# A change to a kernel

A Trainium2 kernel in Tile for eight cores. Each change is traced through the code before it is run; then its result is given, and at the end why.

## The reference

~~~python
import numpy as np
import jax
import jax.numpy as jnp
def _softmax(x, axis=-1):
    return jax.nn.softmax(x, axis=axis)
def _gelu(x):
    return jax.nn.gelu(x, approximate=True)
def _silu(x):
    return jax.nn.silu(x)
def _sigmoid(x):
    return jax.nn.sigmoid(x)
def _layernorm(x, axis=-1, eps=1e-05):
    m = jnp.mean(x, axis=axis, keepdims=True)
    v = jnp.var(x, axis=axis, keepdims=True)
    return (x - m) / jnp.sqrt(v + eps)
def _scatter_add(tgt, idx, src, axis=0):
    return tgt.at[idx].add(src)
def _segment_sum(src, seg, n):
    return jax.ops.segment_sum(src, seg, n)
kernel_name = 'mk_xattn_ffn_d1_seqx_r8_9f8753'
def setup_float32(seed: int=0):
    np.random.seed(seed)
    _w = jnp.asarray
    def _rec_inputs():
        import jax
        import jax.numpy as jnp
        _rk = jax.random.key(0)
        x = -0.0003929 + 0.9999 * jax.random.normal(jax.random.fold_in(_rk, 1), (8, 256, 128), jnp.float32)
        _lenS = 256 - jax.random.randint(jax.random.fold_in(_rk, 7), (8,), 0, max(1, 256 // 4) + 1, jnp.int32)
        _lenS2 = 1601 - jax.random.randint(jax.random.fold_in(_rk, 8), (8,), 0, max(1, 1601 // 4) + 1, jnp.int32)
        _ctx_512P = jax.random.normal(jax.random.fold_in(_rk, 11), (8, 16, 64), jnp.float32)
        _ctx_512c = jax.random.dirichlet(jax.random.fold_in(_rk, 511), 0.3 * jnp.ones((16,), jnp.float32), (8, 1601))
        _ctx_512t = jnp.einsum('bsk,bkd->bsd', _ctx_512c, _ctx_512P)
        _ctx_512t = _ctx_512t * jax.lax.rsqrt(jnp.mean(jnp.square(_ctx_512t)) + 1e-12) * 0.953939
        ctx_512 = 4.13588e-05 + 0.999923 * (_ctx_512t + 0.3 * jax.random.normal(jax.random.fold_in(_rk, 611), (8, 1601, 64), jnp.float32))
        return (x, ctx_512)
    x, ctx_512 = _rec_inputs()
    def _L0_xattn_setup():
        import jax, jax.numpy as jnp
        import numpy as np
        B, LQ, LK = (8, 256, 256)
        QD, KD, VD = (128, 64, 64)
        key = jax.random.key(0)
        ks = jax.random.split(key, 9)
        s = 0.02
        return {'query': jax.random.normal(ks[0], (B, LQ, QD), jnp.float32), 'key': jax.random.normal(ks[1], (B, LK, KD), jnp.float32), 'value': jax.random.normal(ks[2], (B, LK, VD), jnp.float32), 'Wq': jax.random.normal(ks[3], (QD, QD), jnp.float32) * s, 'bq': jnp.zeros((QD,), jnp.float32), 'Wk': jax.random.normal(ks[4], (KD, QD), jnp.float32) * s, 'bk': jnp.zeros((QD,), jnp.float32), 'Wv': jax.random.normal(ks[5], (VD, QD), jnp.float32) * s, 'bv': jnp.zeros((QD,), jnp.float32)}
    _L0_xattn_all = _L0_xattn_setup()
    _L0_xattn_in = {k: v for k, v in _L0_xattn_all.items() if k in ('Wq', 'bq', 'Wk', 'bk', 'Wv', 'bv')}
    del _L0_xattn_all
    def _L0_ffn_setup():
        import jax, jax.numpy as jnp
        import numpy as np
        D, H, O, E, TOPK = (128, 512, 128, 8, 2)
        B, S = (4, 128)
        key = jax.random.key(0)
        ks = jax.random.split(key, 12)
        std = 0.02
        return {'hidden_states': jax.random.normal(ks[0], (B, S, D), dtype=jnp.float32), 'norm_weight': jnp.ones((D,), dtype=jnp.float32), 'router_w': jax.random.normal(ks[1], (E, D), dtype=jnp.float32) * std, 'sw1': jax.random.normal(ks[2], (D, H), dtype=jnp.float32) * (1.0 / np.sqrt(D)), 'sb1': jnp.zeros((H,), dtype=jnp.float32), 'sw2': jax.random.normal(ks[3], (H, O), dtype=jnp.float32) * (1.0 / np.sqrt(H)), 'sb2': jnp.zeros((O,), dtype=jnp.float32), 'ew1': jax.random.normal(ks[4], (E, D, H), dtype=jnp.float32) * (1.0 / np.sqrt(D)), 'eb1': jnp.zeros((E, H), dtype=jnp.float32), 'ew2': jax.random.normal(ks[5], (E, H, O), dtype=jnp.float32) * (1.0 / np.sqrt(H)), 'eb2': jnp.zeros((E, O), dtype=jnp.float32)}
    _L0_ffn_all = _L0_ffn_setup()
    _L0_ffn_in = {k: v for k, v in _L0_ffn_all.items() if k in ('norm_weight', 'router_w', 'sw1', 'sb1', 'sw2', 'sb2', 'ew1', 'eb1', 'ew2', 'eb2')}
    del _L0_ffn_all
    return {'x': x, 'ctx_512': ctx_512, 'L0_xattn_Wq': _L0_xattn_in['Wq'], 'L0_xattn_bq': _L0_xattn_in['bq'], 'L0_xattn_Wk': _L0_xattn_in['Wk'], 'L0_xattn_bk': _L0_xattn_in['bk'], 'L0_xattn_Wv': _L0_xattn_in['Wv'], 'L0_xattn_bv': _L0_xattn_in['bv'], 'L0_ffn_norm_weight': _L0_ffn_in['norm_weight'], 'L0_ffn_router_w': _L0_ffn_in['router_w'], 'L0_ffn_sw1': _L0_ffn_in['sw1'], 'L0_ffn_sb1': _L0_ffn_in['sb1'], 'L0_ffn_sw2': _L0_ffn_in['sw2'], 'L0_ffn_sb2': _L0_ffn_in['sb2'], 'L0_ffn_ew1': _L0_ffn_in['ew1'], 'L0_ffn_eb1': _L0_ffn_in['eb1'], 'L0_ffn_ew2': _L0_ffn_in['ew2'], 'L0_ffn_eb2': _L0_ffn_in['eb2']}
def reference_float32(x, ctx_512, L0_xattn_Wq, L0_xattn_bq, L0_xattn_Wk, L0_xattn_bk, L0_xattn_Wv, L0_xattn_bv, L0_ffn_norm_weight, L0_ffn_router_w, L0_ffn_sw1, L0_ffn_sb1, L0_ffn_sw2, L0_ffn_sb2, L0_ffn_ew1, L0_ffn_eb1, L0_ffn_ew2, L0_ffn_eb2):
    import jax
    import jax.numpy as jnp
    def _L0_xattn_ref(query, key, value, Wq, bq, Wk, bk, Wv, bv):
        import jax, jax.numpy as jnp
        import numpy as np
        B, LQ, LK = (8, 256, 256)
        QD, KD, VD = (128, 64, 64)
        q = jnp.einsum('bld,de->ble', query, Wq) + bq
        k = jnp.einsum('bld,de->ble', key, Wk) + bk
        v = jnp.einsum('bld,de->ble', value, Wv) + bv
        scores = jnp.einsum('bqe,bke->bqk', q, k)
        attn = jax.nn.softmax(scores, axis=-1)
        out = jnp.einsum('bqk,bke->bqe', attn, v)
        return out
    def _L0_ffn_ref(hidden_states, norm_weight, router_w, sw1, sb1, sw2, sb2, ew1, eb1, ew2, eb2):
        import jax, jax.numpy as jnp
        import numpy as np
        D, H, O, E, TOPK = (128, 512, 128, 8, 2)
        B, S = (4, 128)
        b, s, d = hidden_states.shape
        var = jnp.mean(jnp.square(hidden_states), axis=-1, keepdims=True)
        normed = hidden_states * jax.lax.rsqrt(var + 1e-08) * norm_weight
        shared = jnp.maximum(normed @ sw1 + sb1, 0.0) @ sw2 + sb2
        flat = normed.reshape(-1, d)
        T = flat.shape[0]
        probs = jax.nn.sigmoid(flat @ router_w.T)
        scores, idx = jax.lax.top_k(probs, TOPK)
        w = scores / (jnp.sum(scores, axis=-1, keepdims=True) + 1e-06)
        comb = jnp.zeros((T, E), dtype=flat.dtype)
        comb = comb.at[jnp.arange(T)[:, None], idx].add(w)
        h = jnp.maximum(jnp.einsum('td,edh->teh', flat, ew1) + eb1[None, :, :], 0.0)
        eo = jnp.einsum('teh,eho->teo', h, ew2) + eb2[None, :, :]
        routed = jnp.einsum('teo,te->to', eo, comb)
        return shared + routed.reshape(b, s, -1)
    x = x + _L0_xattn_ref(_layernorm(x, axis=-1), ctx_512, ctx_512, L0_xattn_Wq, L0_xattn_bq, L0_xattn_Wk, L0_xattn_bk, L0_xattn_Wv, L0_xattn_bv)
    x = x + _L0_ffn_ref(_layernorm(x, axis=-1), L0_ffn_norm_weight, L0_ffn_router_w, L0_ffn_sw1, L0_ffn_sb1, L0_ffn_sw2, L0_ffn_sb2, L0_ffn_ew1, L0_ffn_eb1, L0_ffn_ew2, L0_ffn_eb2)
    return x
_drawn_inputs = setup_float32
def setup_float32(seed=0):
    import zlib
    import numpy as np
    out = dict(_drawn_inputs(seed))
    spreads = {'L0_xattn_bq': (0.0, 0.278),
     'L0_xattn_bk': (0.0, 0.8),
     'L0_xattn_bv': (0.0, 0.1),
     'L0_ffn_norm_weight': (1.0, 0.2),
     'L0_ffn_sb1': (0.0, 0.1),
     'L0_ffn_sb2': (0.0, 0.1),
     'L0_ffn_eb1': (0.0, 0.1),
     'L0_ffn_eb2': (0.0, 0.1)}
    factors = {}
    for name, (base, spread) in spreads.items():
        noise = np.random.default_rng([zlib.crc32(name.encode()), seed]).standard_normal(out[name].shape)
        drawn = base * np.exp(spread * noise) if base else spread * noise
        out[name] = jnp.asarray(drawn.astype(out[name].dtype))
    for name, factor in factors.items():
        out[name] = (out[name] * factor).astype(out[name].dtype)
    return out
def setup_inputs():
    return {k: jnp.asarray(v).astype(jnp.bfloat16) for k, v in setup_float32(0).items()}
def reference(**inputs):
    out = reference_float32(**{k: v.astype(jnp.float32) for k, v in inputs.items()})
    return jax.tree.map(lambda v: v.astype(jnp.bfloat16), out)
~~~

## The kernel

This version passes the check below.

~~~python
import concourse.bass as bass
from concourse import mybir
from concourse.libnrt import (
    PhysicalAddress,
    get_dma_mask_from_physical,
    logical_to_physical_core_id,
)
BF = mybir.dt.bfloat16
F32 = mybir.dt.float32
ALU = mybir.AluOpType
ACT = mybir.ActivationFunctionType
X = mybir.AxisListType.X
LK = 1601
NT = 13
LAST = LK - 12 * 128
def input_shard_spec():
    ax = ("core_a", "core_b", "hbm")
    return {"x": (ax, None, None), "ctx_512": (ax, None, None)}
def kernel(tc, ins, outs):
    nc = tc.nc
    pe, act, dve, pool_e, sp = nc.tensor, nc.scalar, nc.vector, nc.gpsimd, nc.sync
    ins = {k: v[tuple(slice(None) for _ in v.shape)] for k, v in ins.items()}
    out = outs[0][:, :, :]
    x, ctx = ins["x"], ins["ctx_512"]
    ET = mybir.EngineType
    def row(name):
        return ins[name].rearrange("(o f) -> o f", o=1)
    with (
        nc.allow_non_contiguous_dma(reason="small vectors"),
        tc.sbuf_pool(name="sb", bufs=1) as sb,
        tc.sbuf_pool(name="rot", bufs=4) as rot,
        tc.psum_pool(name="psA", bufs=4) as psA,
        tc.psum_pool(name="psB", bufs=3) as psB,
        tc.psum_pool(name="psC", bufs=1) as psC,
        tc.manual_schedule(engines={ET.PE, ET.Activation, ET.DVE, ET.Pool}),
    ):
        x_sb = sb.tile([128, 2, 128], BF, name="x_sb")
        ctx_sb = sb.tile([128, NT, 64], BF, name="ctx_sb")
        wq = sb.tile([128, 128], BF, name="wq")
        wk = sb.tile([64, 128], BF, name="wk")
        bq = sb.tile([128, 1], BF, name="bq")
        wvb = sb.tile([65, 128], BF, name="wvb")
        vec = sb.tile([9, 128], BF, name="vec")
        cb2 = sb.tile([9, 128], BF, name="cb2")
        b1r = sb.tile([9, 512], BF, name="b1r")
        w1s = [sb.tile([128, n, 512], BF, name=f"w1_{k}") for k, n in enumerate((1, 2, 2, 2, 2))]
        w2s = [sb.tile([128, n, 4, 128], BF, name=f"w2_{k}") for k, n in enumerate((1, 2, 2, 2, 2))]
        def load_experts(g):
            if g == 0:
                sp.dma_start(out=w1s[0][:, 0, :], in_=ins["L0_ffn_sw1"])
                sp.dma_start(
                    out=w2s[0][:, 0, :, :], in_=ins["L0_ffn_sw2"].rearrange("(p b) o -> p b o", b=4)
                )
            else:
                es = slice(2 * g - 2, 2 * g)
                sp.dma_start(out=w1s[g][:], in_=ins["L0_ffn_ew1"][es].rearrange("e d h -> d e h"))
                sp.dma_start(
                    out=w2s[g][:], in_=ins["L0_ffn_ew2"][es].rearrange("e (p b) o -> p e b o", b=4)
                )
        act.dma_start(out=wq[:], in_=ins["L0_xattn_Wq"])
        act.preload_act_table_set("natural_log_exp_and_others")
        sp.dma_start(out=x_sb[:], in_=x[0].rearrange("(p i) d -> p i d", i=2))
        sp.dma_start(out=wk[:], in_=ins["L0_xattn_Wk"])
        pool_e.dma_start(
            out=ctx_sb[:, 0:12, :], in_=ctx[0, 0:1536, :].rearrange("(p j) d -> p j d", j=12)
        )
        sp.dma_start(out=bq[:], in_=ins["L0_xattn_bq"].rearrange("(p f) -> p f", f=1))
        sp.dma_start(out=ctx_sb[0:LAST, 12, :], in_=ctx[0, 1536:LK, :])
        sp.dma_start(out=wvb[0:64, :], in_=ins["L0_xattn_Wv"])
        sp.dma_start(out=wvb[64:65, :], in_=row("L0_xattn_bv"))
        sp.dma_start(out=vec[0:8, :], in_=ins["L0_ffn_router_w"])
        sp.dma_start(out=vec[8:9, :], in_=row("L0_ffn_norm_weight"))
        load_experts(1)
        sp.dma_start(out=b1r[0:8, :], in_=ins["L0_ffn_eb1"])
        sp.dma_start(out=b1r[8:9, :], in_=row("L0_ffn_sb1"))
        load_experts(2)
        sp.dma_start(out=cb2[0:8, :], in_=ins["L0_ffn_eb2"])
        sp.dma_start(out=cb2[8:9, :], in_=row("L0_ffn_sb2"))
        load_experts(3)
        load_experts(4)
        load_experts(0)
        ident = sb.tile([128, 128], BF, name="ident")
        identf = sb.tile([128, 128], F32, name="identf")
        ctxT = sb.tile([65, NT * 128], BF, name="ctxT")
        va = sb.tile([128, NT, 129], BF, name="va")
        warm = sb.tile([128, 512], BF, name="warm")
        eps = sb.tile([128, 1], F32, name="eps")
        eps2 = sb.tile([128, 1], F32, name="eps2")
        every = sb.tile([128, 8, 256], BF, name="every")
        comb = sb.tile([128, 2, 9], F32, name="comb")
        r8 = sb.tile([128, 2, 8], F32, name="r8")
        dve.memset(warm[:], 0.0)
        pool_e.memset(ident[:], 0.0)
        pool_e.affine_select(
            out=ident[:], in_=ident[:], compare_op=ALU.not_equal, fill=1.0, base=0,
            pattern=[[-1, 128]], channel_multiplier=1,
        )
        pool_e.memset(ctxT[64:65, :], 1.0)
        dve.memset(eps[:], 1e-5)
        dve.memset(eps2[:], 1e-13)
        dve.memset(va[:, :, 128:129], 1.0)
        pool_e.tensor_copy(identf[:], ident[:])
        pool_e.memset(comb[:, :, 8:9], 1.0)
        pool_e.memset(r8[:], -1.0)
        pool_e.memset(every[:], 0.0)
        wp = psC.tile([128, 512], F32, name="wp", tag="c")
        def warm_up(n, w=512):
            for _ in range(n):
                pe.matmul(wp[:, 0:w], lhsT=warm[:, 0:128], rhs=warm[:, 0:w], start=True, stop=True)
        warm_up(6)
        st = sb.tile([128, 2, 6], F32, name="st")
        mv = sb.tile([128, 2, 2], F32, name="mv")
        rstd = sb.tile([128, 2], F32, name="rstd")
        xn = sb.tile([128, 2, 128], BF, name="xn")
        xnT = sb.tile([128, 256], BF, name="xnT")
        qs = sb.tile([65, 256], BF, name="qs")
        m_sb = sb.tile([128, 65], BF, name="m_sb")
        bqk = sb.tile([65, 1], F32, name="bqk")
        wqkT = sb.tile([128, 192], BF, name="wqkT")
        dve.memset(m_sb[:, 64:65], 0.0)
        dve.memset(bqk[64:65, :], 0.0)
        def qproj(i):
            sl = slice(i * 128, (i + 1) * 128)
            qp = psB.tile([65, 128], F32, name="qp", tag="b")
            pe.matmul(qp[:], lhsT=m_sb[:], rhs=xnT[:, sl], start=True, stop=True)
            if i == 0:
                act.activation(qs[:, sl], qp[:], ACT.Identity, bias=bqk[:])
            else:
                dve.tensor_scalar(qs[:, sl], qp[:], bqk[:], None, op0=ALU.add)
        def ctx_t(a, b, copy):
            tp = psA.tile([64, 1024], BF, name="tp", tag="a")
            for j in range(a, b):
                n = LAST if j == 12 else 128
                pe.transpose(
                    tp[:, (j - a) * 128 : (j - a) * 128 + n], ctx_sb[0:n, j, :], ident[0:n, 0:n]
                )
            w = min(LK, b * 128) - a * 128
            copy(ctxT[0:64, a * 128 : a * 128 + w], tp[:, 0:w])
        for i in range(2):
            dve.bn_stats(out=st[:, i, :], in_=x_sb[:, i, :])
        for i in range(2):
            dve.bn_aggr(out=mv[:, i, :], in_=st[:, i, :])
        act.activation(rstd[:], mv[:, :, 1], ACT.Ln, bias=eps[:])
        act.activation(rstd[:], rstd[:], ACT.Exp, scale=-0.5)
        wp1 = psB.tile([128, 192], BF, name="wp1", tag="b")
        pe.transpose(wp1[:, 0:128], wq[:], ident[:])
        pe.transpose(wp1[:, 128:192], wk[:], ident[0:64, 0:64])
        warm_up(1)
        act.copy(wqkT[:], wp1[:])
        xp = psB.tile([128, 256], BF, name="xp", tag="b")
        for i in range(2):
            dve.tensor_scalar(
                xn[:, i, :], x_sb[:, i, :], mv[:, i, 0:1], rstd[:, i : i + 1],
                op0=ALU.subtract, op1=ALU.mult,
            )
            pe.transpose(xp[:, i * 128 : (i + 1) * 128], xn[:, i, :], ident[:])
        dve.tensor_copy(xnT[:], xp[:])
        mp = psB.tile([128, 65], F32, name="mp", tag="b")
        pe.matmul(mp[:, 0:64], lhsT=wqkT[:, 0:128], rhs=wqkT[:, 128:192], start=True, stop=True)
        pe.matmul(mp[0:64, 64:65], lhsT=wqkT[:, 128:192], rhs=bq[:], start=True, stop=True)
        act.copy(m_sb[:, 0:64], mp[:, 0:64])
        dve.tensor_copy(bqk[0:64, :], mp[0:64, 64:65])
        ctx_t(0, 4, dve.tensor_copy)
        qproj(0)
        ctx_t(4, 8, act.copy)
        qproj(1)
        pT = sb.tile([128, 2, NT, 128], BF, name="pT")
        groups = ((0, 4), (4, 8), (8, 12), (12, 13))
        def exps(i, g):
            a, b = groups[g]
            n0 = LAST if a == 12 else 128
            sp_ = psB.tile([128, 512], F32, name="sp_", tag="b")
            for j in range(a, b):
                n = LAST if j == 12 else 128
                pe.matmul(
                    sp_[0:n, (j - a) * 128 : (j - a + 1) * 128],
                    lhsT=ctxT[:, j * 128 : j * 128 + n], rhs=qs[:, i * 128 : (i + 1) * 128],
                    start=True, stop=True,
                )
            act.activation(
                pT[0:n0, i, a:b, :],
                sp_[0:n0, 0 : 128 * (b - a)].rearrange("p (j q) -> p j q", q=128), ACT.Exp,
            )
        def values(g):
            a, b = groups[g]
            n0 = LAST if a == 12 else 128
            vv = psA.tile([128, 512], F32, name="vv", tag="a")
            for j in range(a, b):
                n = LAST if j == 12 else 128
                pe.matmul(
                    vv[0:n, (j - a) * 128 : (j - a + 1) * 128],
                    lhsT=ctxT[:, j * 128 : j * 128 + n], rhs=wvb[:], start=True, stop=True,
                )
            dve.tensor_copy(
                va[0:n0, a:b, 0:128],
                vv[0:n0, 0 : 128 * (b - a)].rearrange("p (j o) -> p j o", o=128),
            )
        ovs = {}
        def pv(i, g):
            a, b = groups[g]
            if g == 0:
                ovs[i] = psA.tile([128, 129], F32, name="ov", tag="a")
            for j in range(a, b):
                n = LAST if j == 12 else 128
                pe.matmul(
                    ovs[i][:], lhsT=pT[0:n, i, j, :], rhs=va[0:n, j, :],
                    start=(j == 0), stop=(j == 12),
                )
        x2 = sb.tile([128, 2, 128], F32, name="x2")
        rs = sb.tile([128, 2], F32, name="rs")
        xn2 = sb.tile([128, 2, 128], F32, name="xn2")
        st2 = sb.tile([128, 2, 6], F32, name="st2")
        mv2 = sb.tile([128, 2, 2], F32, name="mv2")
        rstd2 = sb.tile([128, 2], F32, name="rstd2")
        vT = sb.tile([128, 9], F32, name="vT")
        hT = sb.tile([128, 256], BF, name="hT")
        hTf = sb.tile([128, 256], F32, name="hTf")
        def residual(i):
            dve.reciprocal(rs[:, i : i + 1], ovs[i][:, 128:129])
            dve.scalar_tensor_tensor(
                x2[:, i, :], ovs[i][:, 0:128], rs[:, i : i + 1], x_sb[:, i, :],
                op0=ALU.mult, op1=ALU.add,
            )
            dve.bn_stats(out=st2[:, i, :], in_=x2[:, i, :])
            dve.bn_aggr(out=mv2[:, i, :], in_=st2[:, i, :])
        def norm(i):
            act.activation(
                rstd2[:, i : i + 1], mv2[:, i, 1:2], ACT.Ln, bias=eps2[:], scale=1.0 + 1e-8
            )
            act.activation(rstd2[:, i : i + 1], rstd2[:, i : i + 1], ACT.Exp, scale=-0.5)
            dve.tensor_scalar(
                xn2[:, i, :], x2[:, i, :], mv2[:, i, 0:1], rstd2[:, i : i + 1],
                op0=ALU.subtract, op1=ALU.mult,
            )
        def normed(i):
            qsl = slice(i * 128, (i + 1) * 128)
            hp = psB.tile([128, 128], F32, name="hp", tag="b")
            pe.transpose(hp[:], xn2[:, i, :], identf[:])
            act.activation(hT[:, qsl], hp[:], ACT.Copy, scale=vT[:, 8:9])
            dve.tensor_scalar(hTf[:, qsl], hp[:], vT[:, 8:9], None, op0=ALU.mult)
        pr = sb.tile([128, 2, 8], F32, name="pr")
        t8 = sb.tile([128, 2, 8], F32, name="t8")
        pm = sb.tile([128, 2, 8], F32, name="pm")
        den = sb.tile([128, 2], F32, name="den")
        cT = sb.tile([9, 256], BF, name="cT")
        def router(i):
            lg = psB.tile([128, 8], F32, name="lg", tag="b")
            pe.matmul(
                lg[:], lhsT=hTf[:, i * 128 : (i + 1) * 128], rhs=vT[:, 0:8], start=True, stop=True
            )
            act.activation(pr[:, i, :], lg[:], ACT.Exp, scale=-1.0)
            yield
            dve.tensor_scalar(pr[:, i, :], pr[:, i, :], 1.0, None, op0=ALU.add)
            yield
            dve.reciprocal(pr[:, i, :], pr[:, i, :])
            yield
            dve.max(out=t8[:, i, :], in_=pr[:, i, :])
            yield
            dve.tensor_copy(r8[:, i, 0:2], t8[:, i, 0:2])
            dve.scalar_tensor_tensor(
                den[:, i : i + 1], t8[:, i, 0:1], 1e-6, t8[:, i, 1:2], op0=ALU.add, op1=ALU.add
            )
            yield
            dve.match_replace(
                out=pm[:, i, :], in_to_replace=r8[:, i, :], in_values=pr[:, i, :], imm_value=-2.0
            )
            dve.reciprocal(den[:, i : i + 1], den[:, i : i + 1])
            yield
            dve.scalar_tensor_tensor(
                comb[:, i, 0:8], pm[:, i, :], 0.0, pr[:, i, :], op0=ALU.is_lt, op1=ALU.mult
            )
            yield
            dve.tensor_scalar(
                comb[:, i, 0:8], comb[:, i, 0:8], den[:, i : i + 1], None, op0=ALU.mult
            )
            yield
        def comb_t(i):
            cp = psB.tile([9, 128], F32, name="cp", tag="b")
            pe.transpose(cp[:], comb[:, i, :], identf[:])
            act.copy(cT[:, i * 128 : (i + 1) * 128], cp[:])
        b1f = sb.tile([128, 4, 9], F32, name="b1f")
        b1h = sb.tile([128, 4, 9], BF, name="b1h")
        nb1 = sb.tile([128, 4, 9], F32, name="nb1")
        acc = sb.tile([128, 2, 128], F32, name="acc")
        mine = sb.tile([128, 2, 128], BF, name="mine")
        owed = [9, 9]
        def weights(e):
            k, s = (0, 0) if e == 8 else (e // 2 + 1, e % 2)
            return w1s[k][:, s, :].rearrange("d (p b) -> d b p", b=4), w2s[k][:, s, :, :]
        def act_blocks(e):
            return 3 if e in (3, 5, 7) else 2
        class Job:
            def __init__(self, e, tiles):
                self.e, self.tiles = e, tiles
                self.na = act_blocks(e)
                self.n = 128 * len(tiles)
                self.per = 512 // self.n
            def up(self):
                w1e, _ = weights(self.e)
                c0 = self.tiles[0] * 128
                self.hs = rot.tile([128, 4, self.n], BF, name="hs", tag=f"hs{self.n}")
                self.hps = []
                for b in range(4):
                    if b % self.per == 0:
                        self.hps.append(psA.tile([128, self.per, self.n], F32, name="hps", tag="a"))
                    pe.matmul(
                        self.hps[-1][:, b % self.per, :], lhsT=w1e[:, b, :],
                        rhs=hT[:, c0 : c0 + self.n], start=True, stop=True,
                    )
            def relu(self):
                for b in range(4):
                    if b < self.na:
                        act.activation(
                            self.hs[:, b, :], self.hps[b // self.per][:, b % self.per, :],
                            ACT.Relu, bias=b1f[:, b, self.e : self.e + 1],
                        )
                m = 4 - self.na
                dve.tensor_tensor(
                    self.hs[:, self.na :, :], self.hps[-1][:, self.per - m : self.per, :],
                    nb1[:, self.na :, self.e : self.e + 1].to_broadcast([128, m, self.n]),
                    op=ALU.max,
                )
            def down(self):
                _, w2e = weights(self.e)
                self.eo = psB.tile([128, len(self.tiles), 128], F32, name="eo", tag="b")
                for s, i in enumerate(self.tiles):
                    for b in range(4):
                        pe.matmul(
                            self.eo[:, s, :], lhsT=self.hs[:, b, s * 128 : (s + 1) * 128],
                            rhs=w2e[:, b, :], start=(b == 0), stop=(b == 3 and self.e != 8),
                        )
                    if self.e == 8:
                        pe.matmul(
                            self.eo[:, s, :], lhsT=cT[:, i * 128 : (i + 1) * 128], rhs=cb2c[:],
                            start=False, stop=True,
                        )
            def combine(self):
                tl = slice(self.tiles[0], self.tiles[-1] + 1)
                m = len(self.tiles)
                if self.e == 8:
                    dve.tensor_tensor(mine[:], self.eo[:], acc[:], op=ALU.add)
                    return
                part = rot.tile([128, m, 128], F32, name="part", tag=f"part{m}")
                if m == 1:
                    dve.tensor_scalar(
                        part[:, 0, :], self.eo[:, 0, :], comb[:, tl, self.e], None, op0=ALU.mult
                    )
                else:
                    dve.tensor_tensor(
                        part[:], self.eo[:],
                        comb[:, tl, self.e : self.e + 1].to_broadcast([128, m, 128]), op=ALU.mult,
                    )
                first = owed[self.tiles[0]] == 9
                for i in self.tiles:
                    owed[i] -= 1
                pool_e.tensor_tensor(
                    acc[:, tl, :], (x2 if first else acc)[:, tl, :], part[:], op=ALU.add
                )
        cb2c = sb.tile([9, 128], BF, name="cb2c")
        corr = sb.tile([128, 9], F32, name="corr")
        def fix_biases():
            cp = psB.tile([128, 9], F32, name="cp", tag="b")
            for e in range(9):
                _, w2e = weights(e)
                for b in range(act_blocks(e), 4):
                    pe.matmul(
                        cp[:, e : e + 1], lhsT=w2e[:, b, :], rhs=b1h[:, b, e : e + 1],
                        start=(b == act_blocks(e)), stop=(b == 3),
                    )
            act.copy(corr[:], cp[:])
            cq = psB.tile([9, 128], F32, name="cq", tag="b")
            pe.transpose(cq[:], corr[:], identf[:])
            dve.tensor_tensor(cb2c[:], cq[:], cb2[:], op=ALU.add)
        def load_vectors():
            vtp = psB.tile([128, 9], BF, name="vtp", tag="b")
            pe.transpose(vtp[:], vec[:], ident[0:9, 0:9])
            dve.tensor_copy(vT[:], vtp[:])
        def load_biases():
            btp = psB.tile([128, 4, 10], BF, name="btp", tag="b")
            b1v = b1r[:].rearrange("e (p b) -> e b p", b=4)
            for b in range(4):
                pe.transpose(btp[:, b, 0:9], b1v[:, b, :], ident[0:9, 0:9])
            dve.tensor_copy(b1f[:], btp[:, :, 0:9])
            pool_e.tensor_copy(b1h[:], b1f[:])
            pool_e.tensor_scalar(nb1[:], b1f[:], -1.0, None, op0=ALU.mult)
        gate = tc.collective(replica_groups=[list(range(8))], shared_outs=[every[:]], sems=1)
        cc = gate.__enter__()
        def drain(gen, n=99):
            for _ in range(n):
                if next(gen, 0) == 0:
                    return
        exps(0, 0)
        values(0)
        ctx_t(8, 13, dve.tensor_copy)
        exps(0, 1)
        values(1)
        exps(0, 2)
        exps(0, 3)
        values(2)
        exps(1, 0)
        values(3)
        pv(0, 0)
        exps(1, 1)
        pv(0, 1)
        exps(1, 2)
        pv(0, 2)
        pv(0, 3)
        residual(0)
        exps(1, 3)
        load_vectors()
        norm(0)
        load_biases()
        pv(1, 0)
        pv(1, 1)
        pv(1, 2)
        pv(1, 3)
        warm_up(2)
        residual(1)
        normed(0)
        t0 = [Job(e, [0]) for e in (0, 1, 2)]
        t1 = [Job(e, [1]) for e in (0, 1, 2)]
        both = [Job(e, [0, 1]) for e in (3, 4, 5, 6, 7, 8)]
        r0, r1 = router(0), router(1)
        t0[0].up()
        warm_up(1)
        next(r0)
        norm(1)
        t0[0].relu()
        drain(r0, 2)
        t0[1].up()
        normed(1)
        drain(r0, 2)
        t0[1].relu()
        drain(r0, 2)
        t0[2].up()
        t0[0].down()
        warm_up(1)
        drain(r0)
        t0[2].relu()
        t0[0].combine()
        next(r1)
        jobs = t0 + t1 + both
        for k in range(3, len(jobs)):
            jobs[k].up()
            if k == 3:
                jobs[1].down()
            jobs[k - 1].down()
            drain(r1, 2)
            jobs[k].relu()
            drain(r1, 2)
            if k == 3:
                jobs[1].combine()
            jobs[k - 1].combine()
            if k == 4:
                comb_t(0)
            if k == 6:
                comb_t(1)
            if k == 7:
                fix_biases()
        jobs[-1].down()
        jobs[-1].combine()
        ov_out = out.flatten().rearrange("(r p f) -> p r f", r=8, p=128)
        mine_f = mine[:].rearrange("p i f -> p (i f)")
        if True:
            for arm in tc.SwitchCoreId([mybir.EngineType.Pool]):
                rank = arm.logical % 8
                if rank == 0:
                    cc.wait_entry_barrier(synchronizes=[every[:]])
                    inc = 0
                    for r in range(1, 8):
                        src = logical_to_physical_core_id(arm.logical + r, arm.node_id_4)
                        inc += bin(get_dma_mask_from_physical(src, arm.pa.phys)).count("1")
                    cc.wait_inc(cc.sems[0], inc, acquire=[every[:]])
                else:
                    root = logical_to_physical_core_id(arm.logical - rank, arm.node_id_4)
                    pa = PhysicalAddress.from_phys(root, node_id=arm.node_id_4)
                    cc.remote_dma(
                        every[:, rank, :], mine_f, remote_sem=cc.sems[0], pid=pa.pnc,
                        routing_id=pa.rid,
                        dma_engine_mask=get_dma_mask_from_physical(arm.pa.phys, root),
                    )
        gate.__exit__(None, None, None)
        sp.dma_start(out=ov_out[:, 0, :], in_=mine_f)
        sp.dma_start(out=ov_out[:, 1:8, :], in_=every[:, 1:8, :])
~~~

## The check

Each version is built for the chip and then run in the instruction-level simulator with its race detector on. The run must end, and the outputs must be finite and agree with the reference within bounds. A version can fail by a data race, a semaphore race, a deadlock, NaN or inf, wrong values, a read of memory that it has not written, or a refusal by the build. The simulator fills memory that was never written with NaN and refuses most reads of bytes that still belong to an earlier tile. Tile gives a tile its slot at its first write; tiles of one tag take their slots in the order in which the code first writes them, while other ready work may be reordered; a deadlock over slots is found when the kernel is built. The race detector takes semaphore waits and drains, with what follows from them, as order. Queue order serves between TensorE's matmuls and transposes, except in the row-tile case below; on another engine it does not order a compute instruction's write after an earlier compute instruction's read, whatever the distance. It also counts as data races, when nothing orders them, two engines on one PSUM bank and 32-partition quadrant, reads included; two matmuls from different row tiles of one tiling mode into one bank and quadrant; and two Pool instructions in which different Q7 cores both read or both write the same 16 partitions, the cores being counted from each operand's start partition. A wait on an engine's compute instruction covers its earlier compute instructions. Most reads of SBUF or PSUM bytes last written under another tensor's name are refused, padding included.

## Change 1, to the kernel above

~~~diff
--- before.py
+++ after.py
@@ -35,14 +35,14 @@
         tc.manual_schedule(engines={ET.PE, ET.Activation, ET.DVE, ET.Pool}),
     ):
         x_sb = sb.tile([128, 2, 128], BF, name="x_sb")
-        ctx_sb = sb.tile([128, NT, 64], BF, name="ctx_sb")
+        ctx_sb = sb.tile([128, NT + 1, 64], BF, name="ctx_sb")
         wq = sb.tile([128, 128], BF, name="wq")
-        wk = sb.tile([64, 128], BF, name="wk")
+        wk = sb.tile([128, 128], BF, name="wk")
         bq = sb.tile([128, 1], BF, name="bq")
         wvb = sb.tile([65, 128], BF, name="wvb")
-        vec = sb.tile([9, 128], BF, name="vec")
-        cb2 = sb.tile([9, 128], BF, name="cb2")
-        b1r = sb.tile([9, 512], BF, name="b1r")
+        vec = sb.tile([128, 128], BF, name="vec")
+        cb2 = sb.tile([128, 128], BF, name="cb2")
+        b1r = sb.tile([128, 512], BF, name="b1r")
         w1s = [sb.tile([128, n, 512], BF, name=f"w1_{k}") for k, n in enumerate((1, 2, 2, 2, 2))]
         w2s = [sb.tile([128, n, 4, 128], BF, name=f"w2_{k}") for k, n in enumerate((1, 2, 2, 2, 2))]
         def load_experts(g):
@@ -57,10 +57,14 @@
                 sp.dma_start(
                     out=w2s[g][:], in_=ins["L0_ffn_ew2"][es].rearrange("e (p b) o -> p e b o", b=4)
                 )
+        dve.memset(wk[64:128, :], 0.0)
+        dve.memset(vec[:], 0.0)
+        dve.memset(cb2[:], 0.0)
         act.dma_start(out=wq[:], in_=ins["L0_xattn_Wq"])
         act.preload_act_table_set("natural_log_exp_and_others")
         sp.dma_start(out=x_sb[:], in_=x[0].rearrange("(p i) d -> p i d", i=2))
-        sp.dma_start(out=wk[:], in_=ins["L0_xattn_Wk"])
+        sp.dma_start(out=wk[0:64, :], in_=ins["L0_xattn_Wk"])
+        pool_e.memset(ctx_sb[0:LAST, 13, :], 0.0)
         pool_e.dma_start(
             out=ctx_sb[:, 0:12, :], in_=ctx[0, 0:1536, :].rearrange("(p j) d -> p j d", j=12)
         )
@@ -87,7 +91,8 @@
         eps = sb.tile([128, 1], F32, name="eps")
         eps2 = sb.tile([128, 1], F32, name="eps2")
         every = sb.tile([128, 8, 256], BF, name="every")
-        comb = sb.tile([128, 2, 9], F32, name="comb")
+        comb = sb.tile([128, 2, 128], F32, name="comb")
+        corr = sb.tile([128, 128], F32, name="corr")
         r8 = sb.tile([128, 2, 8], F32, name="r8")
         dve.memset(warm[:], 0.0)
         pool_e.memset(ident[:], 0.0)
@@ -100,9 +105,12 @@
         dve.memset(eps2[:], 1e-13)
         dve.memset(va[:, :, 128:129], 1.0)
         pool_e.tensor_copy(identf[:], ident[:])
+        pool_e.memset(b1r[:], 0.0)
+        pool_e.memset(comb[:], 0.0)
         pool_e.memset(comb[:, :, 8:9], 1.0)
+        pool_e.memset(corr[:], 0.0)
+        pool_e.memset(every[:], 0.0)
         pool_e.memset(r8[:], -1.0)
-        pool_e.memset(every[:], 0.0)
         wp = psC.tile([128, 512], F32, name="wp", tag="c")
         def warm_up(n, w=512):
             for _ in range(n):
@@ -113,38 +121,33 @@
         rstd = sb.tile([128, 2], F32, name="rstd")
         xn = sb.tile([128, 2, 128], BF, name="xn")
         xnT = sb.tile([128, 256], BF, name="xnT")
-        qs = sb.tile([65, 256], BF, name="qs")
-        m_sb = sb.tile([128, 65], BF, name="m_sb")
-        bqk = sb.tile([65, 1], F32, name="bqk")
-        wqkT = sb.tile([128, 192], BF, name="wqkT")
-        dve.memset(m_sb[:, 64:65], 0.0)
-        dve.memset(bqk[64:65, :], 0.0)
-        def qproj(i):
-            sl = slice(i * 128, (i + 1) * 128)
-            qp = psB.tile([65, 128], F32, name="qp", tag="b")
-            pe.matmul(qp[:], lhsT=m_sb[:], rhs=xnT[:, sl], start=True, stop=True)
-            if i == 0:
-                act.activation(qs[:, sl], qp[:], ACT.Identity, bias=bqk[:])
-            else:
-                dve.tensor_scalar(qs[:, sl], qp[:], bqk[:], None, op0=ALU.add)
+        qs = sb.tile([128, 256], BF, name="qs")
+        m_sb = sb.tile([128, 128], BF, name="m_sb")
+        bqk = sb.tile([128, 1], F32, name="bqk")
+        wqkT = sb.tile([128, 256], BF, name="wqkT")
+        def qproj():
+            qp = psB.tile([128, 256], F32, name="qp", tag="b")
+            pe.matmul(qp[:], lhsT=m_sb[:], rhs=xnT[:], start=True, stop=True)
+            act.activation(qs[:], qp[:], ACT.Identity, bias=bqk[:])
         def ctx_t(a, b, copy):
-            tp = psA.tile([64, 1024], BF, name="tp", tag="a")
+            tp = psA.tile([128, 1024], BF, name="tp", tag="a")
             for j in range(a, b):
                 n = LAST if j == 12 else 128
                 pe.transpose(
-                    tp[:, (j - a) * 128 : (j - a) * 128 + n], ctx_sb[0:n, j, :], ident[0:n, 0:n]
+                    tp[:, (j - a) * 128 : (j - a) * 128 + n],
+                    ctx_sb[0:n, j : j + 2, :].rearrange("p j d -> p (j d)"), ident[0:n, 0:n],
                 )
             w = min(LK, b * 128) - a * 128
-            copy(ctxT[0:64, a * 128 : a * 128 + w], tp[:, 0:w])
+            copy(ctxT[0:64, a * 128 : a * 128 + w], tp[0:64, 0:w])
         for i in range(2):
             dve.bn_stats(out=st[:, i, :], in_=x_sb[:, i, :])
         for i in range(2):
             dve.bn_aggr(out=mv[:, i, :], in_=st[:, i, :])
         act.activation(rstd[:], mv[:, :, 1], ACT.Ln, bias=eps[:])
         act.activation(rstd[:], rstd[:], ACT.Exp, scale=-0.5)
-        wp1 = psB.tile([128, 192], BF, name="wp1", tag="b")
+        wp1 = psB.tile([128, 256], BF, name="wp1", tag="b")
         pe.transpose(wp1[:, 0:128], wq[:], ident[:])
-        pe.transpose(wp1[:, 128:192], wk[:], ident[0:64, 0:64])
+        pe.transpose(wp1[:, 128:256], wk[:], ident[:])
         warm_up(1)
         act.copy(wqkT[:], wp1[:])
         xp = psB.tile([128, 256], BF, name="xp", tag="b")
@@ -155,15 +158,15 @@
             )
             pe.transpose(xp[:, i * 128 : (i + 1) * 128], xn[:, i, :], ident[:])
         dve.tensor_copy(xnT[:], xp[:])
-        mp = psB.tile([128, 65], F32, name="mp", tag="b")
-        pe.matmul(mp[:, 0:64], lhsT=wqkT[:, 0:128], rhs=wqkT[:, 128:192], start=True, stop=True)
-        pe.matmul(mp[0:64, 64:65], lhsT=wqkT[:, 128:192], rhs=bq[:], start=True, stop=True)
-        act.copy(m_sb[:, 0:64], mp[:, 0:64])
-        dve.tensor_copy(bqk[0:64, :], mp[0:64, 64:65])
+        mp = psB.tile([128, 129], F32, name="mp", tag="b")
+        pe.matmul(mp[:, 0:128], lhsT=wqkT[:, 0:128], rhs=wqkT[:, 128:256], start=True, stop=True)
+        pe.matmul(mp[:, 128:129], lhsT=wqkT[:, 128:256], rhs=bq[:], start=True, stop=True)
+        act.copy(m_sb[:], mp[:, 0:128])
+        dve.tensor_copy(bqk[:], mp[:, 128:129])
         ctx_t(0, 4, dve.tensor_copy)
-        qproj(0)
+        qproj()
         ctx_t(4, 8, act.copy)
-        qproj(1)
+        ctx_t(8, 13, dve.tensor_copy)
         pT = sb.tile([128, 2, NT, 128], BF, name="pT")
         groups = ((0, 4), (4, 8), (8, 12), (12, 13))
         def exps(i, g):
@@ -174,7 +177,7 @@
                 n = LAST if j == 12 else 128
                 pe.matmul(
                     sp_[0:n, (j - a) * 128 : (j - a + 1) * 128],
-                    lhsT=ctxT[:, j * 128 : j * 128 + n], rhs=qs[:, i * 128 : (i + 1) * 128],
+                    lhsT=ctxT[:, j * 128 : j * 128 + n], rhs=qs[0:65, i * 128 : (i + 1) * 128],
                     start=True, stop=True,
                 )
             act.activation(
@@ -237,12 +240,12 @@
             hp = psB.tile([128, 128], F32, name="hp", tag="b")
             pe.transpose(hp[:], xn2[:, i, :], identf[:])
             act.activation(hT[:, qsl], hp[:], ACT.Copy, scale=vT[:, 8:9])
-            dve.tensor_scalar(hTf[:, qsl], hp[:], vT[:, 8:9], None, op0=ALU.mult)
+            act.activation(hTf[:, qsl], hp[:], ACT.Copy, scale=vT[:, 8:9])
         pr = sb.tile([128, 2, 8], F32, name="pr")
         t8 = sb.tile([128, 2, 8], F32, name="t8")
         pm = sb.tile([128, 2, 8], F32, name="pm")
         den = sb.tile([128, 2], F32, name="den")
-        cT = sb.tile([9, 256], BF, name="cT")
+        cT = sb.tile([128, 256], BF, name="cT")
         def router(i):
             lg = psB.tile([128, 8], F32, name="lg", tag="b")
             pe.matmul(
@@ -275,7 +278,7 @@
             )
             yield
         def comb_t(i):
-            cp = psB.tile([9, 128], F32, name="cp", tag="b")
+            cp = psB.tile([128, 128], F32, name="cp", tag="b")
             pe.transpose(cp[:], comb[:, i, :], identf[:])
             act.copy(cT[:, i * 128 : (i + 1) * 128], cp[:])
         b1f = sb.tile([128, 4, 9], F32, name="b1f")
@@ -288,7 +291,7 @@
             k, s = (0, 0) if e == 8 else (e // 2 + 1, e % 2)
             return w1s[k][:, s, :].rearrange("d (p b) -> d b p", b=4), w2s[k][:, s, :, :]
         def act_blocks(e):
-            return 3 if e in (3, 5, 7) else 2
+            return 4 if e == 0 else 3 if e in (3, 5, 7) else 2
         class Job:
             def __init__(self, e, tiles):
                 self.e, self.tiles = e, tiles
@@ -315,6 +318,8 @@
                             ACT.Relu, bias=b1f[:, b, self.e : self.e + 1],
                         )
                 m = 4 - self.na
+                if m == 0:
+                    return
                 dve.tensor_tensor(
                     self.hs[:, self.na :, :], self.hps[-1][:, self.per - m : self.per, :],
                     nb1[:, self.na :, self.e : self.e + 1].to_broadcast([128, m, self.n]),
@@ -334,11 +339,18 @@
                             self.eo[:, s, :], lhsT=cT[:, i * 128 : (i + 1) * 128], rhs=cb2c[:],
                             start=False, stop=True,
                         )
-            def combine(self):
+            def combine(self, direct=False):
                 tl = slice(self.tiles[0], self.tiles[-1] + 1)
                 m = len(self.tiles)
                 if self.e == 8:
                     dve.tensor_tensor(mine[:], self.eo[:], acc[:], op=ALU.add)
+                    return
+                if direct:
+                    for s, i in enumerate(self.tiles):
+                        dve.scalar_tensor_tensor(
+                            acc[:, i, :], self.eo[:, s, :], comb[:, i, self.e : self.e + 1],
+                            acc[:, i, :], op0=ALU.mult, op1=ALU.add,
+                        )
                     return
                 part = rot.tile([128, m, 128], F32, name="part", tag=f"part{m}")
                 if m == 1:
@@ -356,30 +368,29 @@
                 pool_e.tensor_tensor(
                     acc[:, tl, :], (x2 if first else acc)[:, tl, :], part[:], op=ALU.add
                 )
-        cb2c = sb.tile([9, 128], BF, name="cb2c")
-        corr = sb.tile([128, 9], F32, name="corr")
+        cb2c = sb.tile([128, 128], BF, name="cb2c")
         def fix_biases():
             cp = psB.tile([128, 9], F32, name="cp", tag="b")
-            for e in range(9):
+            for e in range(1, 9):
                 _, w2e = weights(e)
                 for b in range(act_blocks(e), 4):
                     pe.matmul(
                         cp[:, e : e + 1], lhsT=w2e[:, b, :], rhs=b1h[:, b, e : e + 1],
                         start=(b == act_blocks(e)), stop=(b == 3),
                     )
-            act.copy(corr[:], cp[:])
-            cq = psB.tile([9, 128], F32, name="cq", tag="b")
+            act.copy(corr[:, 1:9], cp[:, 1:9])
+            cq = psB.tile([128, 128], F32, name="cq", tag="b")
             pe.transpose(cq[:], corr[:], identf[:])
             dve.tensor_tensor(cb2c[:], cq[:], cb2[:], op=ALU.add)
         def load_vectors():
-            vtp = psB.tile([128, 9], BF, name="vtp", tag="b")
-            pe.transpose(vtp[:], vec[:], ident[0:9, 0:9])
-            dve.tensor_copy(vT[:], vtp[:])
+            vtp = psB.tile([128, 128], BF, name="vtp", tag="b")
+            pe.transpose(vtp[:], vec[:], ident[:])
+            dve.tensor_copy(vT[:], vtp[:, 0:9])
         def load_biases():
-            btp = psB.tile([128, 4, 10], BF, name="btp", tag="b")
+            btp = psB.tile([128, 4, 128], BF, name="btp", tag="b")
             b1v = b1r[:].rearrange("e (p b) -> e b p", b=4)
             for b in range(4):
-                pe.transpose(btp[:, b, 0:9], b1v[:, b, :], ident[0:9, 0:9])
+                pe.transpose(btp[:, b, :], b1v[:, b, :], ident[:])
             dve.tensor_copy(b1f[:], btp[:, :, 0:9])
             pool_e.tensor_copy(b1h[:], b1f[:])
             pool_e.tensor_scalar(nb1[:], b1f[:], -1.0, None, op0=ALU.mult)
@@ -391,73 +402,76 @@
                     return
         exps(0, 0)
         values(0)
-        ctx_t(8, 13, dve.tensor_copy)
         exps(0, 1)
         values(1)
         exps(0, 2)
+        values(2)
         exps(0, 3)
-        values(2)
         exps(1, 0)
         values(3)
         pv(0, 0)
+        pv(0, 1)
         exps(1, 1)
-        pv(0, 1)
-        exps(1, 2)
         pv(0, 2)
         pv(0, 3)
         residual(0)
+        exps(1, 2)
+        load_vectors()
+        pv(1, 0)
         exps(1, 3)
-        load_vectors()
+        load_biases()
+        pv(1, 1)
         norm(0)
-        load_biases()
-        pv(1, 0)
-        pv(1, 1)
         pv(1, 2)
         pv(1, 3)
+        residual(1)
         warm_up(2)
-        residual(1)
         normed(0)
-        t0 = [Job(e, [0]) for e in (0, 1, 2)]
-        t1 = [Job(e, [1]) for e in (0, 1, 2)]
-        both = [Job(e, [0, 1]) for e in (3, 4, 5, 6, 7, 8)]
+        t0 = [Job(e, [0]) for e in (0, 1)]
+        t1 = [Job(e, [1]) for e in (0, 1)]
+        both = [Job(e, [0, 1]) for e in (2, 3, 4, 5, 6, 7, 8)]
         r0, r1 = router(0), router(1)
         t0[0].up()
+        norm(1)
         warm_up(1)
         next(r0)
-        norm(1)
         t0[0].relu()
         drain(r0, 2)
         t0[1].up()
+        warm_up(1)
+        drain(r0, 2)
         normed(1)
-        drain(r0, 2)
         t0[1].relu()
-        drain(r0, 2)
-        t0[2].up()
+        drain(r0)
+        t1[0].up()
+        next(r1)
         t0[0].down()
-        warm_up(1)
-        drain(r0)
-        t0[2].relu()
+        t1[0].relu()
+        drain(r1, 2)
         t0[0].combine()
-        next(r1)
+        t1[1].up()
+        t0[1].down()
+        drain(r1, 2)
+        t1[1].relu()
+        drain(r1, 2)
+        t0[1].combine()
         jobs = t0 + t1 + both
-        for k in range(3, len(jobs)):
+        for k in range(4, len(jobs)):
             jobs[k].up()
-            if k == 3:
-                jobs[1].down()
-            jobs[k - 1].down()
-            drain(r1, 2)
+            jobs[k - 2].down()
+            drain(r1, 1)
             jobs[k].relu()
-            drain(r1, 2)
-            if k == 3:
-                jobs[1].combine()
-            jobs[k - 1].combine()
+            drain(r1)
+            jobs[k - 2].combine(direct=k == 10)
             if k == 4:
                 comb_t(0)
             if k == 6:
                 comb_t(1)
             if k == 7:
                 fix_biases()
+        jobs[-2].down()
         jobs[-1].down()
+        jobs[-2].combine(direct=True)
         jobs[-1].combine()
         ov_out = out.flatten().rearrange("(r p f) -> p r f", r=8, p=128)
         mine_f = mine[:].rearrange("p i f -> p (i f)")
~~~

### Trace

1. Hunks in order.
- Tiles: `ctx_sb` gets 14 column blocks. `wk`, `vec`, `cb2` and `b1r` grow to 128 partitions.
- New memsets before the loads: `wk[64:128]`, `vec`, `cb2` on DVE, and `ctx_sb[0:LAST, 13, :]` on Pool. The `wk` load is narrowed to `wk[0:64]`.
- `comb` becomes [128, 2, 128]. `corr` is [128, 128] and moves earlier. New Pool memsets follow the identity: `b1r[:]`, `comb[:]`, `corr[:]`; the `every` memset moves.
- `qs`, `m_sb`, `bqk`, `wqkT`, `mp`, `wp1` widen. `qproj` is one 256-column matmul. The memsets of `m_sb` column 64 and `bqk[64:65]` go.
- `ctx_t` transposes two column blocks into a [128, 1024] tile (tag a). Its third call moves earlier.
- `hTf` is now written by ACT. `comb_t`, `fix_biases`, `load_vectors` and `load_biases` use full 128 rows.
- `act_blocks(0)` is 4. `combine` gains `direct`. The jobs are regrouped, with `down` two jobs behind `up`.

2. `wk`, `vec`, `cb2`. The code has `dve.memset(vec[:], 0.0)` ahead of `sp.dma_start(out=vec[0:8, :], ...)`, and `cb2` likewise. Tile orders each load after its memset, so rows 0 to 8 hold data and rows 9 to 127 hold zero. `wk[64:128]` and `wk[0:64]` are disjoint and cover the tile.

3. Do the removed `m_sb` and `bqk` zeros leave a hole? `wqkT[:, 192:256]` is the transpose of the zero rows of `wk`. So `mp[:, 64:128]` is zero, and `mp[64:128, 128:129]` is zero through `lhsT=wqkT[:, 128:256]`. `act.copy(m_sb[:], mp[:, 0:128])` and `dve.tensor_copy(bqk[:], mp[:, 128:129])` write every byte. Row 64 of `qs` is therefore 0, and the ones row of `ctxT` adds nothing to the scores, as before. The two matmuls into `mp` are single-matmul groups in disjoint columns; the second start clears bits, not data. This closes.

4. `ctx_t` by hand. The operand is `ctx_sb[0:n, j : j + 2, :]`.
- j = 0: n = 128, blocks 0 and 1, all written by the Pool DMA to `ctx_sb[:, 0:12, :]`.
- j = 7: blocks 7 and 8, likewise written.
- j = 12: n = 65, blocks 12 and 13 on partitions 0 to 64. Block 12 comes from `sp.dma_start(out=ctx_sb[0:LAST, 12, :], ...)`, block 13 from the new memset.
- j = 11: n = 128, blocks 11 and 12 on partitions 0 to 127. LAST = 1601 - 1536 = 65, so block 12 is written only on partitions 0 to 64.

Who writes `ctx_sb[65:128, 12, :]`? The writers of `ctx_sb` are the DMA to blocks 0 to 11, the DMA to block 12 on 0:65 and the memset of block 13 on 0:65. None reaches those 63 partitions × 64 elements. The old code read block 12 only with n = 65. So the j = 11 transpose, in `ctx_t(8, 13, dve.tensor_copy)`, reads bytes never written.

5. Do those values spread? They sit in columns 64 to 127 of the operand and become PSUM rows 64 to 127 of `tp`. The evacuation reads `tp[0:64, 0:w]` only. Even if NaN times a zero of the identity fills a whole output row, rows 0 to 63 come from columns 0 to 63, which are all block 11. The attention result is unharmed; the read itself is what the check names as a failure, and it is independent of schedule.

6. `b1r`. Program order is `sp.dma_start(out=b1r[0:8, :], in_=ins["L0_ffn_eb1"])`, then `b1r[8:9]`, and only later, after `pool_e.tensor_copy(identf[:], ident[:])`, `pool_e.memset(b1r[:], 0.0)`. Unlike `vec` and `cb2`, the memset follows the load in the code. Tile records the write-after-write in that order, so Pool waits for both DMAs and then zeroes rows 0 to 8 as well. No race arises, and no cycle, since those DMAs need nothing from Pool. But `load_biases` then transposes zeros: `b1f`, `b1h` and `nb1` are all 0. The inputs draw `eb1` and `sb1` with spread 0.1, so each hidden unit loses its bias. With w2 near 1/sqrt(512) and about half of 512 units active, the error is roughly 0.1 × sqrt(256/512) ≈ 0.07 per expert output, far above bf16 rounding. A run that reached the comparison would show wrong values.

7. `comb`, `corr`, `cb2c`. `comb[:]` is zeroed before its column 8 is set to 1, and the router writes columns 0 to 7. `corr[:]` is zeroed, then `act.copy(corr[:, 1:9], cp[:, 1:9])`; column 0 of `cp` is neither written nor read. Column 0 of `corr` stays 0, which suits expert 0 with all four blocks on ACT. Each bias column's group in `cp` finishes before the next start. Rows 9 to 127 of `cT` and `cb2c` are zero, so the K = 128 matmul adds nothing extra.

8. Relu with na = 4: m = 0 returns before the empty slices are formed. Expert 1 has per = 4 and m = 2, reading blocks 2 and 3 of one bank; ACT and DVE share that tile, which Tile serialises per bank.

9. Job loop. There are 11 jobs and k runs 4 to 10. k = 4: up 4, down 2, relu 4, combine 2. k = 7: down 5, combine 5, `fix_biases`. k = 10: down 8, `combine(direct=True)` for expert 6; then jobs 9 (direct) and 10. Every job is combined once. First combines are job 0 for tile 0 and job 2 for tile 1, both seeing `owed` = 9 and reading `x2`. Direct combines come later, so `acc` is already written.

10. Slots. Tag a: a two-tile job takes two of 4 banks and its relu frees them. Tag b: at the tail two `eo` tiles are live of 3. `hs128` has four users for 4 buffers; `hs256` has three live at once. In order on each engine, no cycle appears. `vtp` is 256 B and `btp` 1 KiB per partition, each within a bank.

11. Weighing. Two faults are certain on every schedule: the j = 11 transpose reads unwritten partitions 65 to 127 of block 12, and the late memset wipes `b1r`. The first occurs early, before attention, and is a read that the check refuses; the second shows only in the final comparison. The expected first failure is the uninitialised read; if that read were tolerated because its rows are dropped, wrong values would follow.

Verdict before the run: it reads memory that it has not written, or goes out of bounds (chance of passing: 3 in 100).

### Result

The version gave wrong values.

~~~text
AssertionError: relative error 6.471448e-02 > 2e-2
assert 0.0647144809162839 < 0.02
~~~

## Trying a fix

Step 6 found it: the late `pool_e.memset(b1r[:], 0.0)` erases the biases, hence relative error 6.471448e-02 against 2e-2. Zeroing must precede both loads. Step 4's unwritten partitions 65 to 127 of block 12 went unreported; zeroing blocks 12 and 13 first mends them.

~~~diff
--- before.py
+++ after.py
@@ -61,9 +61,10 @@
         dve.memset(vec[:], 0.0)
         dve.memset(cb2[:], 0.0)
+        dve.memset(b1r[:], 0.0)
         act.dma_start(out=wq[:], in_=ins["L0_xattn_Wq"])
         act.preload_act_table_set("natural_log_exp_and_others")
         sp.dma_start(out=x_sb[:], in_=x[0].rearrange("(p i) d -> p i d", i=2))
         sp.dma_start(out=wk[0:64, :], in_=ins["L0_xattn_Wk"])
-        pool_e.memset(ctx_sb[0:LAST, 13, :], 0.0)
+        pool_e.memset(ctx_sb[:, 12:14, :], 0.0)
         pool_e.dma_start(
             out=ctx_sb[:, 0:12, :], in_=ctx[0, 0:1536, :].rearrange("(p j) d -> p j d", j=12)
@@ -106,5 +107,4 @@
         dve.memset(va[:, :, 128:129], 1.0)
         pool_e.tensor_copy(identf[:], ident[:])
-        pool_e.memset(b1r[:], 0.0)
         pool_e.memset(comb[:], 0.0)
         pool_e.memset(comb[:, :, 8:9], 1.0)
~~~

With `b1r` zeroed ahead of its loads, rows 0 to 8 keep the biases and rows 9 to 127 stay zero, so `b1f`, `b1h` and `nb1` are right. Block 12's load now waits for a Pool memset that waits for nothing, so no cycle arises. No tile or slot is added. The remaining risk is a smaller numeric fault hidden behind the lost biases, or an order that the removed Pool wait happened to supply. Chance of passing: 91 in 100.

The patched version passed the check.

The pass confirms that the values now agree within 2e-2. The patch cures the erased biases; it was not run on a chip. Only the `b1r` edit can change the output: by step 5 the bytes that the wider zeroing of `ctx_sb` adds reach only rows of `tp` that are never copied out. That zeroing gives every byte that the j = 11 transpose reads a writer. Putting the `b1r` memset on Pool, ahead of the loads, would serve too.

## Why change 1 failed

The rule comes from program order as Tile keeps it: of two overlapping writes, the one written later in the code lands last. It is properly synchronised, so it makes no race. Before the change nothing zeroed `b1r`: it had nine rows, the two loads filled them all, and the transposes took `ident[0:9, 0:9]`. A chip would compute the same wrong values, because the semaphores enforce this order there too.

The trace in hindsight. Step 6 found the cause. Step 4 is right that the j = 11 operand takes partitions 65 to 127 of block 12, which no line of the failing version writes. The false step is step 11's inference that this is "a read that the check refuses" and so the first failure: the run reached the comparison. The end of step 5 matches the check's wording, yet step 5 had already shown that the unwritten columns reach only `tp` rows 64 to 127, which the copy of `tp[0:64, 0:w]` drops. The check says that unwritten memory is filled with NaN, and that most reads of an earlier tile's bytes are refused; here the j = 11 transpose's read of unwritten bytes, which nothing later consumes, did not stop the run. The patched version writes those bytes, so its pass says nothing more of that read. Step 6's estimate of about 0.07 was an absolute size, so its nearness to the reported relative error proves nothing.

To carry over. When a tile is padded and zeroed whole, check that the memset stands before the loads into it in the code, since a later one is ordered after them and erases them without a race. Follow an unwritten read by a PE transpose, such as the j = 11 one, to its consumers before ranking it first.
